# A change to a kernel

A Trainium2 kernel in Tile. Each change is traced through the code before it is run; then its result is given, and at the end why.

## The inputs

The reference program's inputs, by name, type and shape:

~~~text
L0_attn_x: float32 [8, 512, 128]
L0_attn_w_qkv: float32 [384, 128]
L0_attn_w_out: float32 [128, 128]
L0_ffn_ln1_g: float32 [128]
L0_ffn_ln1_b: float32 [128]
L0_ffn_ln2_g: float32 [128]
L0_ffn_ln2_b: float32 [128]
L0_ffn_w_qkv: float32 [128, 384]
L0_ffn_w_o: float32 [128, 128]
L0_ffn_w_gate: float32 [128, 8]
L0_ffn_w1: float32 [8, 128, 512]
L0_ffn_b1: float32 [8, 512]
L0_ffn_w2: float32 [8, 512, 128]
L0_ffn_b2: float32 [8, 128]
~~~

## The kernel

This version passes the check below. Parts that the changes do not touch are left out, as marked.

~~~python
from collections import deque
from contextlib import ExitStack
import concourse.bass as bass
import concourse.tile as tile
from concourse import mybir
from concourse.masks import make_identity
from concourse._compat import with_exitstack
F32 = mybir.dt.float32
I32 = mybir.dt.int32
BF16 = mybir.dt.bfloat16
AF = mybir.ActivationFunctionType
ALU = mybir.AluOpType
AX = mybir.AxisListType
PSUM = bass.MemoryType.PSUM
P = 128
B, S, D = 8, 512, 128
NT = S // P
H, HD = 16, 8
R = 4
HP = 32
E, F = 8, 512
NF = F // P
EPS = 1e-5
NEG = -1e30
SCALE = HD ** -0.5
PHASES = ((0, 7), (7, 8))
RS = B * S + P
ROW = D + 2
NOWHERE = 1 << 20
IN_ORDER = {getattr(mybir.EngineType, e) for e in ("PE", "Activation", "DVE", "Pool")}
AHEAD = 8
LAT = {"PE": 0.21, "ACT": 0.08, "DVE": 0.08, "POOL": 0.08, "SP": 2.5}
OVER = {"ACT": 0.11, "DVE": 0.085, "POOL": 0.05, "SP": 0.0}
TURN = 0.11
SWITCH = {"rf": 0.2, "fr": 0.14, "ff": 0.09}
AHEAD_OF = 5.2
PAIR, ONE = "pair", "one"
AHEAD_MOST = 60.0
LAG_B = 3.8
C_LATE = 3.6
C_FIRST = -2.7
CLOSE = True
LENT = 13
DRAIN, DRAIN_LATE = 0.32, 0.1
RUN = 4.6
class Res:
    def __init__(self, items):
        self.items = list(items)
        self.free = [(0.0, i) for i in range(len(self.items))]
        self.lent = None
    def lend(self, item):
        self.lent = len(self.items)
        self.items.append(item)
        self.free.append((0.0, self.lent))
    def choice(self, op):
        return sorted(f for f in self.free if not (op.late and f[1] == self.lent))
class Banks:
    def __init__(self, tile, n):
        self.tile, self.at = tile, [0.0] * n
    def start(self, t, pairs, ones):
        for s in sorted({t} | {a for a in self.at if a is not None and a > t}):
            if self.choose(s, pairs, ones) is not None:
                return s
        return None
    def choose(self, t, pairs, ones):
        free = [a is not None and a <= t for a in self.at]
        got = []
        for _ in range(pairs):
            i = next((i for i in range(0, len(free), 2) if free[i] and free[i + 1]), None)
            if i is None:
                return None
            free[i] = free[i + 1] = False
            got.append((i, 2))
        for _ in range(ones):
            can = [i for i in range(len(free)) if free[i]]
            if not can:
                return None
            i = min(can, key=lambda i: (free[i ^ 1], i))
            free[i] = False
            got.append((i, 1))
        return got
class Op:
    def __init__(self, eng, dur, fn, deps, due, acq, rel, lane):
        self.eng, self.dur, self.fn, self.due, self.lane = eng, dur, fn, due, lane
        self.acq, self.rel = acq, rel
        self.outs, self.wait, self.ready, self.cont, self.done, self.shape, self.late = [], 0, 0.0, False, False, None, False
        for d in deps:
            if d is not None:
                self.wait += 1
                d.outs.append(self)
class Schedule:
    def __init__(self, banks):
        self.ops, self.held, self.banks = [], {}, banks
    def add(self, eng, dur, fn, deps=(), due=0.0, acq=(), rel=(), lane=None):
        op = Op(eng, dur, fn, deps, due, acq, rel, lane)
        self.ops.append(op)
        return op
    def starts(self, op):
# ... lines 99 to 104 left out
        for res, _ in op.acq:
# ... lines 106 to 112 left out
    def run(self):
# ... lines 114 to 116 left out
        todo = {e: [] for e in LAT}
        left = len(self.ops)
        self.rows = sorted((o for o in self.ops if o.lane is not None), key=lambda o: o.due)
        for op in self.ops:
            if op.wait == 0:
                todo[op.eng].append(op)
        while left:
            best = None
# ... lines 125 to 136 left out
            for o in todo["PE"]:
# ... lines 138 to 142 left out
                if o.lane is None:
                    full.append((max(s, max(lane) + (
                        SWITCH["rf"] if mode == "row" else SWITCH["ff"] * (shape != o.shape))), o))
                else:
                    rows.append((max(s, lane[o.lane] + (SWITCH["fr"] if mode == "full" else 0.0)), o))
            pick = None
            if rows:
# ... lines 150 to 184 left out
            if banks:
                pairs = sum(res is PAIR for res, _ in o.acq)
                for key, (i, n) in zip(banks, self.banks.choose(t, pairs, len(banks) - pairs)):
                    self.held[key] = (n, i)
                    self.banks.at[i : i + n] = [None for _ in range(n)]
# ... lines 190 to 198 left out
            if o.eng == "PE":
# ... lines 200 to 203 left out
                else:
                    if mode == "full":
                        lane = [lane[0] + SWITCH["fr"], lane[1] + SWITCH["fr"]]
                    lane[o.lane] = o.end
                    mode = "row"
# ... lines 209 to 211 left out
            for key in o.rel:
# ... lines 213 to 215 left out
                else:
                    res.free.append((o.end + LAT[o.eng], i))
            for d in o.outs:
                d.wait -= 1
                same = d.eng == o.eng and o.eng in ("DVE", "ACT", "POOL") or (
                    o.eng == "PE" and d.eng == "PE" and o.lane == d.lane)
                d.ready = max(d.ready, o.end + (0.035 * (o.eng != "PE") if same else LAT[o.eng]))
                if d.wait == 0:
                    todo[d.eng].append(d)
            self.span = o.end
    def __getitem__(self, key):
        res, i = self.held[key]
        if isinstance(res, int):
            return self.banks.tile[:, i : i + res] if res > 1 else self.banks.tile[:, i]
        return res.items[i]
# ... lines 231 to 249 left out
):
    nc = tc.nc
    cp = ctx.enter_context(tc.tile_pool(name="const", bufs=1))
    keep = ctx.enter_context(tc.tile_pool(name="keep", bufs=1))
    ps = ctx.enter_context(tc.tile_pool(name="ps", bufs=1, space=PSUM))
    dram = ctx.enter_context(tc.tile_pool(name="dram", bufs=1, space=bass.MemoryType.DRAM))
    psum = ps.tile([P, 8, 512], F32, name="psum")
    w1_sb = keep.tile([P, E * F], F32, name="w1_sb")
# ... lines 258 to 262 left out
    warm = cp.tile([P, 1], F32, name="warm")
    nc.vector.memset(warm, 0.0)
    nc.scalar.activation(warm, warm, AF.Exp)
    ident = cp.tile([P, P], F32, name="ident")
    make_identity(nc, ident)
    masks = cp.tile([P, 2, 4, P], BF16, name="masks")
    eye = cp.tile([P, 4, HP], BF16, name="eye")
    with tc.tile_pool(name="mload", bufs=1) as ml:
        mask_f = ml.tile([P, 2, 4, P], F32, name="mask_f")
        eye_f = ml.tile([P, 4, HP], F32, name="eye_f")
# ... lines 273 to 292 left out
    GT, LT = 0, 1
    kmask = cp.tile([P, 4], F32, name="kmask")
# ... lines 295 to 297 left out
    augp = cp.tile([P, 4], F32, name="augp")
# ... lines 299 to 301 left out
    aug = cp.tile([P, 4], F32, name="aug")
    nc.vector.tensor_scalar(aug, augp, -1.0, None, ALU.mult)
    def aug_of(v):
        return (v + 2) % 4
    rev = cp.tile([P, NT, E], F32, name="rev")
    ebase = cp.tile([P, NT, E], F32, name="ebase")
# ... lines 308 to 310 left out
    nhalf = cp.tile([P, NT], F32, name="nhalf")
    nc.gpsimd.memset(nhalf, -0.5)
    ones = cp.tile([P, P], F32, name="ones")
    nc.gpsimd.memset(ones, 1.0)
    before = cp.tile([P, P], F32, name="before")
# ... lines 316 to 319 left out
    NBMAX = max((b1_ - b0_) * 2 * NT + E - 1 for b0_, b1_ in PHASES)
    iot = cp.tile([P, NBMAX], I32, name="iot")
    nc.gpsimd.iota(iot, pattern=[[1, NBMAX]], base=0, channel_multiplier=0)
    blockno = cp.tile([P, NBMAX], F32, name="blockno")
    nc.vector.tensor_copy(blockno, iot)
    iop = cp.tile([P, 1], I32, name="iop")
    nc.gpsimd.iota(iop, pattern=[[0, 1]], base=0, channel_multiplier=1)
    part = cp.tile([P, 1], F32, name="part")
    nc.vector.tensor_copy(part, iop)
    upto = cp.tile([P, E, E], F32, name="upto")
# ... lines 330 to 334 left out
    blank = cp.tile([P, ROW], F32, name="blank")
# ... lines 336 to 339 left out
    rows = cp.tile([4, P], F32, name="rows")
# ... lines 341 to 344 left out
    lnp = cp.tile([P, 4], F32, name="lnp")
    nc.vector.tensor_copy(lnp, pr[:, 0:4])
    b1_sb = cp.tile([E, F], F32, name="b1_sb")
    nc.scalar.dma_start(b1_sb, b1)
    wg_sb = cp.tile([P, E], F32, name="wg_sb")
    nc.scalar.dma_start(wg_sb, w_gate)
    w_in = [cp.tile([P, 3, D], F32, name=f"w_in{L}") for L in range(2)]
    wo = [cp.tile([P, D], F32, name=f"wo{L}") for L in range(2)]
# ... lines 353 to 358 left out
    w2_sb = keep.tile([P, E * NF * D], F32, name="w2_sb")
    xsum_d = dram.tile([B, S, D], F32, name="xsum_d")
    xs_d, ys_d = [], []
    for i, (b0_, b1_) in enumerate(PHASES):
        xs_d.append(dram.tile([E * RS + P, ROW], F32, name=f"xs{i}"))
        ys_d.append(dram.tile([(b1_ - b0_) * S * 2, D], F32, name=f"ys{i}"))
# ... lines 365 to 367 left out
    def scatter(kind, i, dst, index, src, rows):
        inst = nc.gpsimd.indirect_dma_start(
            dst, bass.IndirectOffsetOnAxis(ap=index, axis=0), src, None,
            bounds_check=rows - 1, oob_is_err=False,
        ).ins
        done = (scattered if kind == "xs" else returned)[i]
        tc.declare_no_dep(inst, group=f"{kind}{i}", reason="distinct rows")
        tc.add_to_no_dep_group(f"{kind}{i}", inst)
        done.append(inst)
    def after_all(inst, done):
        for d in done:
            tc.add_manual_dep(
                inst.ins, d.name,
                mybir.DependencyInfo(mybir.DependencyClass.Sync, mybir.DependencyReason.DATA),
                reason="reads rows that any of them wrote",
            )
    with tc.tile_pool(name="att", bufs=2) as ap, tc.tile_pool(
        name="moe", bufs=2
    ) as mp, tc.manual_schedule(engines=IN_ORDER):
        vbuf = []
        for i in range(2):
            t = ap.tile([P, NT, R, 4, HP], F32, name=f"vbuf{i}", bufs=1)
# ... lines 390 to 395 left out
        for vp in range(2):
            t = ap.tile([P, NT, P], F32, name=f"mxbuf{vp}", bufs=1)
            nc.gpsimd.memset(t, 0.0)
            mxbuf.append(t)
            t = ap.tile([P, 22, 2 * R], F32, name=f"mabuf{vp}", bufs=1)
# ... lines 401 to 403 left out
        add = sch.add
        BIG, SMALL = PAIR, ONE
        PT = [
            Res([ap.tile([P, R, 512], F32, name=f"p{i}_{n}", bufs=1) for n in range(k)])
# ... lines 408 to 411 left out
        def tags(n):
            return Res([None] * n)
        XIN, X1, XH, ACTT, QC, KV = tags(4), tags(4), tags(2), tags(2), tags(3), tags(3)
        VB, OSB, QM, OH, RT, XS, ROWT = (
            tags(2), tags(2), tags(2), tags(3), tags(1), tags(1), tags(2)
        )
        MX, MA = [tags(1) for _ in range(2)], [tags(1) for _ in range(2)]
        xin, x1, actT, osb, qc, kv, vb = {}, {}, {}, {}, {}, {}, {}
        got = {}
# ... lines 421 to 425 left out
        DUR = (30.0, 40.0)
        begin, t = [], 0.0
        for L, _ in sets:
            begin.append(t)
            t += DUR[L]
        END = t
        def transposes(bank, src):
            for t in range(NT):
                nc.tensor.transpose(bank[:, t * P : (t + 1) * P], src[t], ident)
        def norm(key, src, dst, after, due, gap, acq=(), rel=()):
            st = {}
            def stats():
                st["st"] = ap.tile([P, NT, 6], F32, tag="st", name=f"st_{key}", bufs=2)
                for t in range(NT):
                    nc.vector.bn_stats(st["st"][:, t, :], src()[:, t, :])
            def aggr():
                st["mv"] = ap.tile([P, NT, 2], F32, tag="mv", name=f"mv_{key}", bufs=2)
                st["rstd"] = ap.tile([P, NT], F32, tag="rstd", name=f"rstd_{key}", bufs=2)
                for t in range(NT):
                    nc.vector.bn_aggr(st["mv"][:, t, :], st["st"][:, t, :])
                nc.vector.tensor_scalar(st["rstd"], st["mv"][:, :, 1], EPS, None, ALU.add)
            def power():
                nc.gpsimd.tensor_tensor(st["rstd"], st["rstd"], nhalf, ALU.pow)
            def apply(t):
                nc.gpsimd.tensor_scalar(
                    dst(t), src()[:, t, :], st["mv"][:, t, 0:1], st["rstd"][:, t : t + 1],
                    ALU.subtract, ALU.mult,
                )
# ... lines 454 to 462 left out
        def load_x(b):
            def f():
                if b == 0:
                    xin[b] = x0
                    return
                xin[b] = ap.tile([P, NT, D], F32, tag="xin", name=f"xin{b}", bufs=4)
                nc.sync.dma_start(xin[b], x[b].rearrange("(t p) d -> p t d", p=P))
            got["xin", b] = add(
                "SP", 0.1, f, due=b * DUR[0] - 20, acq=[(XIN, ("xin", b))] if b else ()
            )
        def pre(n, L, b):
# ... lines 474 to 477 left out
            else:
                def dst(t):
                    if t == 0:
                        xh[0] = ap.tile([P, NT, D], F32, tag="xh", name=f"xh{b}")
                    return xh[0][:, t, :]
# ... lines 483 to 485 left out
            def turn():
                transposes(sch["pt", n], [src()[:, t, :] for t in range(NT)])
            def evict():
                a = actT[L, b] = ap.tile([P, S], F32, tag="actT", name=f"actT{L}_{b}")
                if L == 0:
                    nc.scalar.copy(a, sch["pt", n])
                else:
                    nc.scalar.activation(
                        a, sch["pt", n], AF.Identity, bias=lnp[:, 1:2], scale=lnp[:, 0:1]
                    )
# ... lines 496 to 498 left out
            def mul(key, c):
                nc.tensor.matmul(sch[key, n], w_in[L][:, c, :], actT[L, b], start=True, stop=True)
            def q_out():
                qc[L, b] = ap.tile([P, S], F32, tag="qc", name=f"qc{L}_{b}", bufs=3)
                nc.scalar.copy(qc[L, b], sch["pq", n])
            def k_out(v):
                if v == 0:
                    kv[L, b] = ap.tile([P, 4, S], F32, tag="kv", name=f"kv{L}_{b}", bufs=3)
                w = aug_of(v)
                nc.scalar.activation(
                    kv[L, b][:, v, :], sch["pk", n], AF.Identity, bias=aug[:, w : w + 1],
                    scale=kmask[:, v : v + 1],
                )
# ... lines 512 to 521 left out
            def val():
                for t in range(NT):
                    nc.tensor.matmul(
                        sch["pv", n][:, t * P : (t + 1) * P], actT[L, b][:, t * P : (t + 1) * P],
                        w_in[L][:, 2, :], start=True, stop=True,
                    )
            def val_out(w):
                if w == 0:
                    vb[n] = sch["vb", n]
                vd = vb[n].rearrange("p t r v c -> p (t r) v c")
                vs = sch["pv", n].rearrange("p (u i w d) -> p u i w d", i=2, w=2, d=HD)
                nc.vector.tensor_copy(vd[:, :, w::2, HD * w : HD * (w + 1)], vs[:, :, :, w, :])
# ... lines 534 to 538 left out
        def a_tiles(L):
            own = [[(q, q * P, q * P, P, vv) for q in range(NT)] for vv in range(2)]
            if L == 0:
                prev = [[(q, (q - 1) * P, (q - 1) * P, P, vv) for q in range(1, NT)]
                        for vv in range(2)]
                return [t for vv in range(2) for t in (
                    ("own", vv, own[vv], GT, NT), ("prev", vv, prev[vv], LT, 3))]
            far = [[(3, 0, 0, 3 * P, vv), (1, 3 * P, 0, P, vv)] for vv in range(2)]
            return [t for vv in range(2) for t in (
                ("own", vv, own[vv], GT, NT), ("far", vv, far[vv], None, 4))] + [
                ("two", None, [(2, 0, 0, 2 * P, 0), (2, 2 * P, 0, 2 * P, 1)], None, 4)]
        def b_tiles(L):
            if L == 0:
                return [t for vv in range(2) for t in (
                    (0, [(0, 0, 0, 2 * P, vv), (1, 2 * P, P, 2 * P, vv)],
                     [(True, [0], 2 * P), (False, [P], 2 * P)]),
                    (1, [(2, 0, 2 * P, 2 * P, vv), (3, 2 * P, 3 * P, P, vv)],
                     [(True, [0, 2 * P], 0), (False, [P], 0)]))]
            return [t for vv in range(2) for t in (
                (0, [(0, 0, 0, 4 * P, vv)], [(True, [0], 0)]),
                (1, [(1, 0, P, 3 * P, vv), (3, 3 * P, 3 * P, P, vv)], [(True, [0, 3 * P], 0)]))] + [
                (2, [(2, 0, 2 * P, 2 * P, 0), (2, 2 * P, 2 * P, 2 * P, 1)], [(True, [0], 2 * P)])]
# ... lines 561 to 599 left out
            def top():
                t = sch[key]
                m = mabuf[vp].rearrange("p n (r c) -> p r n c", c=2)[:, 2 * pr : 2 * pr + 2]
                if what == "two":
                    m, u = m[:, :, 20], t.rearrange("p j (n k) -> p j n k", k=2 * P)
                else:
                    u = t.rearrange("p j (n k) -> p j n k", k=P)[:, :, 0:nb, :]
                    m = m[:, :, {"own": slice(0, 4), "prev": slice(19, 22),
                                 "far": slice(7, 20, 4)}[what], vv]
                nc.vector.tensor_reduce(out=m, in_=u, axis=AX.X, op=ALU.max)
            return add("DVE", {4: 1.23, 3: 0.96}[nb], top, [o], due - 3, rel=[key])
        def p_key(n, vp, m_):
            return ("p", n, vp, m_)
# ... lines 613 to 617 left out
            def go(m):
                blk, c0, o0, pw_, pv = parts[m]
                for j in range(2):
                    r = 2 * pr + j
                    g = slice(HP * r, HP * (r + 1))
                    nc.tensor.matmul(
                        sch[keys[j]][:, c0 : c0 + pw_],
                        kv[L, b][g, 2 * vp + pv, blk * P : (blk + 1) * P],
                        qm[n, vp][g, o0 : o0 + pw_], start=(m == 0), stop=(m == len(parts) - 1),
                    )
# ... lines 628 to 637 left out
            def ex(j):
                nc.scalar.activation(
                    sch[pk_][:, 2 * pr + j, 0:w], sch[keys[j]][:, 0:w], AF.Exp, scale=SCALE
                )
# ... lines 642 to 649 left out
        def select(n, L, vp, m_, deps, due):
# ... lines 651 to 657 left out
                    def f(c0=c0, s=s, dist=dist):
                        pt = sch[pk_]
                        if dist:
                            o_ = pt.rearrange("p r (n k) -> p (r n) k", k=dist)[:, :, c0 : c0 + P]
                        else:
                            o_ = pt[:, :, c0 : c0 + P]
                        nc.gpsimd.affine_select(
                            out=o_, in_=o_, compare_op=ALU.is_ge, fill=0.0, base=0,
                            pattern=[[0, o_.shape[1]], [s, P]], channel_multiplier=-s,
                        )
                    o = add("POOL", 1.1 if dist else 0.64, f, deps if o is None else [o], due)
            return o
        def values_of(n, L, b, vp, m_, due, deps, last):
            tiles = b_tiles(L)
            parts = tiles[m_][1]
            pk_, key = p_key(n, vp, m_), ("po", n, vp)
            o = None
            for m, (kb, c0, q0, w, vv) in enumerate(parts):
                first = m_ == 0 and m == 0
                end = m_ == len(tiles) - 1 and m == len(parts) - 1
                def f(kb=kb, c0=c0, q0=q0, w=w, vv=vv, first=first, end=end):
                    split = L == 0 and vv == 0 and kb > 0 and w > P
                    for o_ in (0, P) if split else (0,):
                        k = P if split else w
                        for r in range(R):
                            nc.tensor.matmul(
                                sch[key][HP * r : HP * (r + 1), q0 + o_ : q0 + o_ + k],
                                vb[n][:, kb, r, 2 * vp + vv, :],
                                sch[pk_][:, r, c0 + o_ : c0 + o_ + k], start=first, stop=end,
                            )
# ... lines 688 to 694 left out
        def pair(n, L, b, vp):
# ... lines 696 to 703 left out
            def mx_view():
                m = mxbuf[vp].rearrange("p q (r c e) -> p q r c e", r=R, c=4)
                return m[:, :, :, a // 8 : a // 8 + 2, 0]
            def top(q):
                m = mabuf[vp].rearrange("p n (r c) -> p r c n", c=2)
                if L == 1 and q == 3:
                    src = m[:, :, :, 3:16:4]
                else:
                    src = m[:, :, :, q : q + 19 : 18]
                nc.vector.tensor_reduce(out=mx_view()[:, q], in_=src, axis=AX.X, op=ALU.max)
# ... lines 714 to 719 left out
            def turn():
                transposes(sch["pm", n, vp], [mxbuf[vp][:, q, :] for q in range(NT)])
            def put():
                qm[n, vp] = ap.tile([P, S], F32, tag="qm", name=f"qm{n}_{vp}")
                nc.vector.tensor_tensor(qm[n, vp], sch["pm", n, vp], qc[L, b], ALU.add)
# ... lines 725 to 742 left out
            def o_out():
                oh[0] = ap.tile([P, S], F32, tag="oh", name=f"oh{n}_{vp}", bufs=3)
                nc.scalar.copy(oh[0], sch["po", n, vp])
            o = add("ACT", 0.59, o_out, [last], t3, acq=[(OH, ("oh", n, vp))],
                    rel=[("po", n, vp)] + ([("vb", n)] if vp == 1 else []))
            def turn_o():
                transposes(sch["tr", n, vp], [oh[0][:, q * P : (q + 1) * P] for q in range(NT)])
            def recip():
                if vp == 0:
                    osb[L, b] = ap.tile([P, NT, D], F32, tag="osb", name=f"osb{L}_{b}")
                u = sch["tr", n, vp].rearrange("p (u c) -> p u c", c=HP)
                rs[0] = ap.tile([P, NT * R, 2, 1], F32, tag="rs", name=f"rs{n}_{vp}")
                nc.vector.reciprocal(rs[0][:, :, :, 0], u[:, :, 16:18])
            def scaled():
                u = sch["tr", n, vp].rearrange("p (u c) -> p u c", c=HP)
                o_ = osb[L, b].rearrange("p q (r v d) -> p (q r) v d", r=R, v=4)
                nc.vector.tensor_tensor(
                    o_[:, :, 2 * vp : 2 * vp + 2, :],
                    u[:, :, 0:16].rearrange("p u (v d) -> p u v d", v=2),
                    rs[0].to_broadcast([P, NT * R, 2, HD]), ALU.mult,
                )
# ... lines 764 to 772 left out
        def project(n, L, b, resid, due, rel):
            oT, r = {}, {}
            def turn():
                transposes(sch["pj", n], [osb[L, b][:, t, :] for t in range(NT)])
            def evict():
                oT[0] = ap.tile([P, S], F32, tag="oh", name=f"oT{n}", bufs=3)
                nc.scalar.copy(oT[0], sch["pj", n])
            def mul():
                for t in range(NT):
                    nc.tensor.matmul(
                        sch["py", n][:, t * P : (t + 1) * P], oT[0][:, t * P : (t + 1) * P], wo[L],
                        start=True, stop=True,
                    )
            def plus():
                r[0] = ap.tile([P, NT, D], F32, tag="r", name=f"r{n}", bufs=1)
                nc.vector.tensor_tensor(
                    r[0].rearrange("p t d -> p (t d)"), sch["py", n],
                    resid().rearrange("p t d -> p (t d)"), ALU.add,
                )
# ... lines 792 to 798 left out
        def post0(n, b, due):
            o, r = project(n, 0, b, lambda: xin[b], due, [("xin", b)] if b else [])
            def dst(t):
                if t == 0:
                    x1[b] = ap.tile([P, NT, D], F32, tag="x1", name=f"x1_{b}", bufs=4)
                return x1[b][:, t, :]
            got["x1", b] = norm(f"o{b}", lambda: r[0], dst, [o], due + 5, 1.5,
                                acq=[(X1, ("x1", b))], rel=[("r", n)])
        run_of, row = {}, {}
        def post1(n, b, due):
            o, r = project(n, 1, b, lambda: x1[b], due, [])
            xsum = {}
            def total():
                xsum[0] = ap.tile([P, NT, D], F32, tag="xsum", name=f"xsum{b}", bufs=1)
                nc.gpsimd.tensor_tensor(xsum[0], x1[b], r[0], ALU.add)
            def store():
                nc.sync.dma_start(xsum_d[b].rearrange("(t p) d -> p t d", p=P), xsum[0])
            s = add("POOL", 1.27, total, [o], due + 8, acq=[(XS, ("xs", b))], rel=[("x1", b)])
            s = got["stored", b] = add("SP", 0.1, store, [s], due + 9, rel=[("xs", b)])
            def dst(t):
                if t == 0:
                    row[b] = ap.tile([P, 2, NT, ROW], F32, tag="row", name=f"row{b}")
                return row[b][:, 0, t, 0:D]
# ... lines 822 to 824 left out
            def turn():
                transposes(sch["pt1", n], [row[b][:, 0, t, 0:D] for t in range(NT)])
            def evict():
                xT[0] = ap.tile([P, S], F32, tag="actT", name=f"xfT{b}")
                nc.scalar.activation(
                    xT[0], sch["pt1", n], AF.Identity, bias=lnp[:, 3:4], scale=lnp[:, 2:3]
                )
# ... lines 832 to 839 left out
        def gating(n, b, xT, after, copied, due):
            ph = phase_of[b]
            T = {}
            def g(nm, *w):
                T[nm] = ap.tile([P, *w], F32, tag=nm, name=f"{nm}{b}", bufs=1)
                return T[nm]
            def bc(t):
                return t.to_broadcast([P, NT, E])
            def logits():
                for t in range(NT):
                    nc.tensor.matmul(
                        sch["pl", n][:, t * E : (t + 1) * E], xT[0][:, t * P : (t + 1) * P], wg_sb,
                        start=True, stop=True,
                    )
            ch = []
            def on(dur, f):
                ch.append((dur, f))
            def run(after, due, gap, acq=(), rel=()):
                o = after
                for i, (dur, f) in enumerate(ch):
                    o = add("DVE", dur, f, o if isinstance(o, list) else [o], due + gap * i,
                            rel=rel if i == 0 else ())
                ch.clear()
                return o
            V = nc.vector
            def ex():
                nc.scalar.activation(g("pr", NT, E), T["lg"], AF.Exp)
            def dest():
                for k in range(2):
                    nc.gpsimd.iota(
                        row[b][:, k, :, D].bitcast(I32), pattern=[[2 * P, NT]],
                        base=2 * S * (b - PHASES[ph][0]) + k, channel_multiplier=2,
                    )
            def places():
                pp = sch["pp", n]
                nc.tensor.matmul(
                    pp[:, 0 : NT * E], before, T["both"].rearrange("p t e -> p (t e)"), start=True,
                    stop=False,
                )
                nc.tensor.matmul(
                    pp[:, 0 : NT * E], ones, run_of[ph][:, 0:NT].rearrange("p t e -> p (t e)"),
                    start=False, stop=True,
                )
# ... lines 883 to 919 left out
            def seen0():
                seen = T["seen"] = ap.tile([P, NT + 1, E], F32, tag="seen", name=f"seen{b}")
                if b == PHASES[ph][0]:
                    V.memset(seen[:, 0], 0.0)
                else:
                    V.tensor_copy(seen[:, 0], run_of[ph][:, NT])
                run_of[ph] = seen
# ... lines 927 to 942 left out
            for k in range(2):
                on(0.2, lambda k=k: V.tensor_tensor(
                    T["hits"][:, k], T["hits"][:, k], T["at"][:, 0], ALU.mult))
            on(0.22, lambda: V.tensor_reduce(
                out=g("posf", 2, NT).rearrange("p k t -> p (k t)"),
                in_=T["hits"].rearrange("p k t e -> p (k t) e"), axis=AX.X, op=ALU.add))
            def pos():
                T["pos"] = ap.tile([P, 2, NT], I32, tag="pos", name=f"pos{b}")
                V.tensor_copy(T["pos"], T["posf"])
            on(0.2, pos)
            o = got["gated"] = run([o, m], due + 14, 0.5, rel=[("pp", n)])
            for i in range(2 * NT):
                t, k = divmod(i, 2)
                o = add("POOL", 1.28, lambda t=t, k=k: scatter(
                    "xs", ph, xs_d[ph], T["pos"][:, k, t : t + 1], row[b][:, k, t, :], E * RS + P
                ), [o], due + 17 + i)
            done = add("SP", 2.0, lambda: None, [o], due + 20, rel=[("row", b)])
            got["sent", b] = o
            if b == PHASES[ph][1] - 1:
                table(n, ph, o, due + 17)
        tables = {}
        def table(n, ph, after, due):
            NB, M = (PHASES[ph][1] - PHASES[ph][0]) * 2 * NT + E - 1, (
                PHASES[ph][1] - PHASES[ph][0]) * NT
            T = {}
            def g(nm, *w, dt=F32, kept=False):
                T[nm] = mp.tile(
                    [P, *w], dt, tag=f"{nm}{ph}" if kept else nm, name=f"{nm}_{ph}", bufs=1
                )
                return T[nm]
            def counts():
                nc.tensor.matmul(
                    sch["pcnt", ph][:, 0:E], ones, run_of[ph][:, NT], start=True, stop=True
                )
            def tails():
                cnt = g("cnt", E, 1)
                nc.vector.tensor_copy(cnt[:, :, 0], sch["pcnt", ph][:, 0:E])
                tail, taili = g("tail", E), g("taili", E, dt=I32)
                nc.vector.scalar_tensor_tensor(
                    tail, cnt[:, :, 0], part[:, 0:1], ebase[:, 0], ALU.add, ALU.add
                )
                nc.vector.tensor_copy(taili, tail)
            def split():
                cnt, more, nb = T["cnt"], g("more", E, M), g("nb", 1, E)
                nc.vector.scalar_tensor_tensor(
                    more, blockno[:, 0:M].rearrange("p (o m) -> p o m", o=1).to_broadcast([P, E, M]),
                    float(P), cnt.to_broadcast([P, E, M]), ALU.mult, ALU.is_lt,
                )
                nc.vector.tensor_reduce(out=nb[:, 0], in_=more, axis=AX.X, op=ALU.add)
                acc, ends = g("acc", E, E), g("ends", 1, E)
                nc.vector.tensor_tensor(acc, upto, nb.to_broadcast([P, E, E]), ALU.mult)
                nc.vector.tensor_reduce(out=ends[:, 0], in_=acc, axis=AX.X, op=ALU.add)
            def owner():
                nb, ends = T["nb"], T["ends"]
                ind, indn = g("ind", NB, E), g("indn", NB, E)
                nc.vector.tensor_tensor(
                    ind, ends.to_broadcast([P, NB, E]),
                    blockno[:, 0:NB].rearrange("p (j o) -> p j o", o=1).to_broadcast([P, NB, E]),
                    ALU.is_le,
                )
                nc.vector.tensor_tensor(indn, ind, nb.to_broadcast([P, NB, E]), ALU.mult)
                ej, sj = g("ej", NB), g("sj", NB)
                nc.vector.tensor_reduce(out=ej, in_=ind, axis=AX.X, op=ALU.add)
                nc.vector.tensor_reduce(out=sj, in_=indn, axis=AX.X, op=ALU.add)
            def addresses():
                ej, sj, rj = T["ej"], T["sj"], g("rj", NB)
                nc.vector.tensor_tensor(sj, blockno[:, 0:NB], sj, ALU.subtract)
                nc.vector.tensor_scalar(rj, ej, float(RS), None, ALU.mult)
                nc.vector.scalar_tensor_tensor(rj, sj, float(P), rj, ALU.mult, ALU.add)
                rji = g("rji", NB, dt=I32, kept=True)
                nc.vector.tensor_scalar(rj, rj, float(E * RS), None, ALU.min)
                nc.vector.tensor_copy(rji, rj)
                nc.vector.tensor_scalar(ej, ej, float(E - 1), None, ALU.min)
                eji = g("eji", NB, dt=I32, kept=True)
                nc.vector.tensor_scalar(sj, ej, float(F), None, ALU.mult)
                nc.vector.tensor_copy(eji, sj)
                bji = g("bji", NB, dt=I32, kept=True)
                nc.vector.tensor_scalar(sj, ej, float(D), None, ALU.mult)
                nc.vector.tensor_copy(bji, sj)
                nc.vector.tensor_scalar(
                    g("oh", NB), ej, part[:, 0:1], None, ALU.is_equal
                )
            def biases():
                for c in range(NF):
                    nc.tensor.matmul(
                        sch["pb", ph][:, c * NB : (c + 1) * NB], b1_sb[:, c * P : (c + 1) * P],
                        T["oh"][0:E], start=True, stop=True,
                    )
            def bias_out():
                bias = g("bias", NF, NB, kept=True)
                nc.scalar.copy(bias.rearrange("p c j -> p (c j)"), sch["pb", ph][:, 0 : NF * NB])
                tables[ph] = T["rji"], T["eji"], T["bji"], bias
            o = add("PE", 0.2, counts, [got["gated"]], due, acq=[(SMALL, ("pcnt", ph))])
            o = add("DVE", 0.5, tails, [o], due + 1, rel=[("pcnt", ph)])
            s = after
            for e in range(E):
                s = add("POOL", 1.28, lambda e=e: scatter(
                    "xs", ph, xs_d[ph], T["taili"][:, e : e + 1], blank, E * RS + P
                ), [o, s], due + 9 + e)
            got["filled", ph] = s
            o = add("DVE", 1.2, split, [o], due + 2)
            o = add("DVE", 1.6, owner, [o], due + 3)
            o = add("DVE", 2.0, addresses, [o], due + 4)
            o = add("PE", 0.7, biases, [o], due + 5, acq=[(SMALL, ("pb", ph))])
            got["table", ph] = add("ACT", 0.4, bias_out, [o], due + 6, rel=[("pb", ph)])
        PEng, DVng, SPng = (
            mybir.EngineType.PE, mybir.EngineType.DVE, mybir.EngineType.SP
        )
        XB, MXT, MY, GB = tags(AHEAD + 4), tags(3), tags(3), tags(3)
        WC = Res([w1_sb[:, i * F : (i + 1) * F] for i in range(E)])
        xb, xT, eo, gb, hT = {}, {}, {}, {}, {}
        def block(k, ph, j, due):
            tag = ("e", k)
            def load():
                rji = tables[ph][0]
                r = nc.values_load(
                    rji[0:1, j : j + 1], engines=(SPng,), min_val=0, max_val=E * RS,
                    skip_runtime_bounds_check_because="the table is clipped",
                )
                xb[k] = mp.tile([P, ROW], F32, tag="xb", name=f"xb{k}", bufs=AHEAD + 4)
                after_all(nc.sync.dma_start(xb[k], xs_d[ph][bass.ds(r, P)]), scattered[ph])
            def turn_x():
                eo[k] = nc.values_load(
                    tables[ph][1][0:1, j : j + 1], engines=(PEng,), min_val=0, max_val=(E - 1) * F,
                    skip_runtime_bounds_check_because="the table is clipped",
                )
                nc.tensor.transpose(sch["mx", k][:, 0:P], xb[k][:, 0:D], ident)
            def x_out():
                xT[k] = mp.tile([P, P], F32, tag="mxT", name=f"mxT{k}", bufs=3)
                nc.vector.tensor_scalar(
                    xT[k], sch["mx", k][:, 0:P], lnp[:, 2:3], lnp[:, 3:4], ALU.mult, ALU.add
                )
            def fetch():
                r = nc.values_load(
                    tables[ph][2][0:1, j : j + 1], engines=(SPng,), min_val=0, max_val=(E - 1) * D,
                    skip_runtime_bounds_check_because="the table is clipped",
                )
                nc.sync.dma_start(sch["wc", k], w1.rearrange("e d f -> (e d) f")[bass.ds(r, D)])
            def second():
                r = nc.values_load(
                    tables[ph][2][0:1, j : j + 1], engines=(DVng,), min_val=0, max_val=(E - 1) * D,
                    skip_runtime_bounds_check_because="the table is clipped",
                )
                gb[k] = mp.tile([P, D], F32, tag="gb", name=f"gb{k}", bufs=3)
                nc.vector.tensor_scalar(
                    gb[k], got["b2"][:, bass.ds(r, D)], xb[k][:, D + 1 : D + 2], None, ALU.mult
                )
            def up():
                x_, w_ = xT.pop(k), sch["wc", k]
                for c in range(NF):
                    nc.tensor.matmul(
                        sch["mh", k][:, c * P : (c + 1) * P], w_[:, c * P : (c + 1) * P], x_,
                        start=True, stop=True,
                    )
            def gelu(c):
                if c == 0:
                    hT[k] = ap.tile([P, F], F32, tag="qc", name=f"hT{k}", bufs=3)
                nc.scalar.activation(
                    hT[k][:, c * P : (c + 1) * P], sch["mh", k][:, c * P : (c + 1) * P],
                    AF.Gelu_apprx_tanh, bias=tables[ph][3][:, c, j : j + 1], scale=1.0,
                )
            def down():
                h, py = hT.pop(k), sch["my", k]
                for c in range(NF):
                    nc.tensor.matmul(
                        py[:, 0:D], h[:, c * P : (c + 1) * P], w2_sb[:, bass.ds(eo[k] + c * D, D)],
                        start=(c == 0), stop=(c == NF - 1),
                    )
            def y_out():
                got["y", k] = mp.tile([P, D], F32, tag="my", name=f"my{k}", bufs=3)
                nc.vector.scalar_tensor_tensor(
                    got["y", k], sch["my", k][:, 0:D], xb[k][:, D + 1 : D + 2], gb.pop(k), ALU.mult,
                    ALU.add,
                )
            def back():
                n = (PHASES[ph][1] - PHASES[ph][0]) * S * 2
                scatter("ys", ph, ys_d[ph], xb.pop(k)[:, D : D + 1].bitcast(I32), got["y", k], n)
            x_ = add("SP", 0.3, load, [got["table", ph], got["filled", ph]],
                     due - 14, acq=[(XB, ("xb", k))])
            o = add("PE", 0.2, turn_x, [x_, got.get(("turned", k - 1))], due - 5,
                    acq=[(SMALL, ("mx", k)), (MXT, ("mxT", k))])
            got["turned", k] = o
            o = add("DVE", 0.35, x_out, [o], due - 4, rel=[("mx", k)])
            w_ = add("SP", 0.3, fetch, [got["table", ph], got["weights"]], due - 14,
                     acq=[(WC, ("wc", k))])
            g_ = add("DVE", 0.75, second, [x_, got["weights"]], due - 3, acq=[(GB, ("gb", k))])
            o = add("PE", 0.86, up, [o, w_], due, acq=[(SMALL, ("mh", k)), (QC, ("hT", k))],
                    rel=[("mxT", k), ("wc", k)])
            us = [
                add("ACT", 0.37, lambda c=c: gelu(c), [o], due + 3 + 0.01 * c,
                    rel=[("mh", k)] if c == NF - 1 else ())
                for c in range(NF)
            ]
            for u in us:
                u.shape = "gelu"
            o = add("PE", 0.86, down, us, due + 3.5, acq=[(SMALL, ("my", k)), (MY, ("yt", k))], rel=[("hT", k)])
            o = add("DVE", 0.35, y_out, [o, g_], due + 4, rel=[("my", k), ("gb", k)])
            o = add("POOL", 1.28, back, [o], due + 6)
            d = add("SP", 0.0, lambda: None, [o], due + 6, rel=[("yt", k), ("xb", k)])
            got["back", k] = o
        def finish(b, after, due):
            ph = phase_of[b]
            r0 = (b - PHASES[ph][0]) * S * 2
            T = {}
            def first():
                T["r"] = ap.tile([P, NT, D], F32, tag="xin", name=f"fr{b}", bufs=4)
                nc.sync.dma_start(T["r"], xsum_d[b].rearrange("(t p) d -> p t d", p=P))
            def rows_(h):
                T[h] = ap.tile([P, 2, 2, D], F32, tag="oh", name=f"yl{b}_{h}", bufs=3)
                after_all(nc.sync.dma_start(
                    T[h], ys_d[ph][r0 + h * S : r0 + (h + 1) * S].rearrange(
                        "(t p k) d -> p t k d", p=P, k=2
                    )
                ), returned[ph])
            def plus(h, k):
                rh = T["r"][:, 2 * h : 2 * h + 2]
                (nc.gpsimd, nc.vector)[k].tensor_tensor(rh, rh, T[h][:, :, k, :], ALU.add)
            def stats():
                T["st"] = ap.tile([P, NT, 6], F32, tag="st", name=f"st_f{b}", bufs=2)
                for t in range(NT):
                    nc.vector.bn_stats(T["st"][:, t, :], T["r"][:, t, :])
            def aggr():
                T["mv"] = ap.tile([P, NT, 2], F32, tag="mv", name=f"mv_f{b}", bufs=2)
                T["rstd"] = ap.tile([P, NT], F32, tag="rstd", name=f"rstd_f{b}", bufs=2)
                for t in range(NT):
                    nc.vector.bn_aggr(T["mv"][:, t, :], T["st"][:, t, :])
                nc.vector.tensor_scalar(T["rstd"], T["mv"][:, :, 1], EPS, None, ALU.add)
            def power():
                nc.gpsimd.tensor_tensor(T["rstd"], T["rstd"], nhalf, ALU.pow)
            def apply(t):
                r = T["r"]
                nc.vector.tensor_scalar(
                    r[:, t, :], r[:, t, :], T["mv"][:, t, 0:1], T["rstd"][:, t : t + 1],
                    ALU.subtract, ALU.mult,
                )
            def store():
                nc.sync.dma_start(out[b].rearrange("(t p) d -> p t d", p=P), T["r"])
            f = add("SP", 0.1, first, [got["stored", b]], due, acq=[(XIN, ("fr", b))])
            ps_ = []
            for h in range(2):
                o = add("SP", 0.1, lambda h=h: rows_(h), [after, f], due, acq=[(OH, ("yl", b, h))])
                o = add("POOL", 0.8, lambda h=h: plus(h, 0), [o, f], due + 4)
                ps_.append(add("DVE", 0.42, lambda h=h: plus(h, 1), [o], due + 5,
                               rel=[("yl", b, h)]))
            o = add("DVE", 0.86, stats, ps_, due + 6)
            o = add("DVE", 0.6, aggr, [o], due + 7)
            o = add("POOL", 1.05, power, [o], due + 8)
            for t in range(NT):
                o = add("DVE", 0.27, lambda t=t: apply(t), [o], due + 9)
            add("SP", 0.1, store, [o], due + 10, rel=[("fr", b)])
        def late_weights():
            nc.tensor.transpose(sch["pw2", 0][:, 0:P], w0[:, 3, :], ident)
        def wo_out():
            nc.vector.tensor_copy(wo[0], sch["pw2", 0][:, 0:P])
        def second_bias():
            t = ap.tile([P, 4, S], F32, tag="kv", name="b2_sb", bufs=3)
            got["b2"] = t.rearrange("p v s -> p (v s)")[:, 0 : E * D]
            nc.sync.dma_start(
                got["b2"], b2.rearrange("(o e) d -> o (e d)", o=1).to_broadcast([P, E * D])
            )
        def experts_weights():
            nc.sync.dma_start(
                w2_sb.rearrange("p (e c d) -> p e c d", e=E, c=NF),
                w2.rearrange("e (c p) d -> p e c d", p=P),
            )
            for d in xs_d:
                nc.scalar.dma_start(d[E * RS : E * RS + P], blank)
        VB.items = vbuf
        o = add("PE", TURN, late_weights, (), 8.0, acq=[(SMALL, ("pw2", 0))])
        got["wo"] = add("DVE", 0.3, wo_out, [o], 9.0, rel=[("pw2", 0)])
        for b in range(B):
            load_x(b)
        for n, (L, b) in enumerate(sets):
            pre(n, L, b)
            for vp in range(2):
                due = pair(n, L, b, vp)
            (post0, post1)[L](n, b, due)
        lent.append(got["stage"])
        o = add("SP", 0.1, experts_weights, lent, END - 60.0)
        o = add("SP", 1.0, second_bias, [o], END - 50.0, acq=[(KV, "b2")])
        got["weights"] = add("SP", 8.0, lambda: None, [o], END - 60.0)
        k, due = 0, END + 14.0
        for ph, (b0, b1_) in enumerate(PHASES):
            N = (b1_ - b0) * 2 * NT + E - 1
            for j in range(N):
                block(k, ph, j, due)
                k, due = k + 1, due + 2.0
            for i, b in enumerate(range(b0, b1_)):
                finish(b, got["back", k - 1], due + (8 + 5 * i if ph == 0 else 8))
        sch.run()
_INS = [
    'L0_attn_x', 'L0_attn_w_qkv', 'L0_attn_w_out', 'L0_ffn_ln1_g', 'L0_ffn_ln1_b',
    'L0_ffn_ln2_g', 'L0_ffn_ln2_b', 'L0_ffn_w_qkv', 'L0_ffn_w_o', 'L0_ffn_w_gate',
    'L0_ffn_w1', 'L0_ffn_b1', 'L0_ffn_w2', 'L0_ffn_b2',
]
_OUTS = [((8, 512, 128), 'float32')]
def kernel(**inputs):
    import numpy as _np
    import concourse.bacc as _bacc
    import concourse.tile as _tile
    from concourse import mybir as _mybir
    from concourse.bass_utils import run_bass_kernel_spmd as _run
    nc = _bacc.Bacc("TRN2", target_bir_lowering=False, num_devices=1)
    arrays, args = {}, []
    for name in _INS:
        a = _np.ascontiguousarray(inputs[name])
        arrays[f"in_{name}_dram"] = a
        args.append(nc.dram_tensor(f"in_{name}_dram", a.shape, _mybir.dt.from_np(a.dtype), kind="ExternalInput").ap())
    for i, (shape, dtype) in enumerate(_OUTS):
        dt = _mybir.dt.from_np(_np.dtype(dtype))
        args.append(nc.dram_tensor(f"out_{i}_dram", shape, dt, kind="ExternalOutput").ap())
    with _tile.TileContext(nc) as tc:
        attn_moe_kernel(tc, *args)
    r = _run(nc, [arrays], core_ids=[0])
    got = tuple(r.results[0][f"out_{i}_dram"] for i in range(len(_OUTS)))
    return got[0]
~~~

## The check

Each version is built for the chip and then run in the instruction-level simulator with its race detector on. The run must end, and the outputs must be finite and agree with the reference within bounds. A version can fail by a data race, a semaphore race, a deadlock, NaN or inf, wrong values, a read of memory that it has not written, or a refusal by the build. The simulator fills memory that was never written with NaN and refuses most reads of bytes that still belong to an earlier tile. Tile gives a tile its slot at its first write; tiles of one tag take their slots in the order in which the code first writes them, while other ready work may be reordered; a deadlock over slots is found when the kernel is built. The race detector takes semaphore waits and drains, with what follows from them, as order. Queue order serves between TensorE's matmuls and transposes, except in the row-tile case below; on another engine it does not order a compute instruction's write after an earlier compute instruction's read, whatever the distance. It also counts as data races, when nothing orders them, two engines on one PSUM bank and 32-partition quadrant, reads included; two matmuls from different row tiles of one tiling mode into one bank and quadrant; and two Pool instructions in which different Q7 cores both read or both write the same 16 partitions, the cores being counted from each operand's start partition. A wait on an engine's compute instruction covers its earlier compute instructions. Most reads of SBUF or PSUM bytes last written under another tensor's name are refused, padding included.

## Change 1, to the kernel above

~~~diff
--- before.py
+++ after.py
@@ -23,7 +23,7 @@
 EPS = 1e-5
 NEG = -1e30
 SCALE = HD ** -0.5
-PHASES = ((0, 7), (7, 8))
+PHASES = ((0, 6), (6, 8))
 RS = B * S + P
 ROW = D + 2
 NOWHERE = 1 << 20
@@ -1140,60 +1140,68 @@
             o = add("POOL", 1.28, back, [o], due + 6)
             d = add("SP", 0.0, lambda: None, [o], due + 6, rel=[("yt", k), ("xb", k)])
             got["back", k] = o
-        def finish(b, after, due):
+        def finish(b, h, after, due, room):
             ph = phase_of[b]
-            r0 = (b - PHASES[ph][0]) * S * 2
-            T = {}
+            r0 = (b - PHASES[ph][0]) * S * 2 + h * S
+            T, HT_ = {}, NT // 2
             def first():
-                T["r"] = ap.tile([P, NT, D], F32, tag="xin", name=f"fr{b}", bufs=4)
-                nc.sync.dma_start(T["r"], xsum_d[b].rearrange("(t p) d -> p t d", p=P))
-            def rows_(h):
-                T[h] = ap.tile([P, 2, 2, D], F32, tag="oh", name=f"yl{b}_{h}", bufs=3)
+                T["r"] = ap.tile([P, HT_, D], F32, tag="xin", name=f"fr{b}_{h}", bufs=4)
+                nc.sync.dma_start(
+                    T["r"], xsum_d[b, h * S // 2 : (h + 1) * S // 2].rearrange("(t p) d -> p t d", p=P)
+                )
+            def rows_():
+                T["y"] = room() if room else ap.tile(
+                    [P, HT_, 2, D], F32, tag="oh", name=f"yl{b}_{h}", bufs=3
+                )
                 after_all(nc.sync.dma_start(
-                    T[h], ys_d[ph][r0 + h * S : r0 + (h + 1) * S].rearrange(
-                        "(t p k) d -> p t k d", p=P, k=2
-                    )
+                    T["y"], ys_d[ph][r0 : r0 + S].rearrange("(t p k) d -> p t k d", p=P, k=2)
                 ), returned[ph])
-            def plus(h, k):
-                rh = T["r"][:, 2 * h : 2 * h + 2]
-                (nc.gpsimd, nc.vector)[k].tensor_tensor(rh, rh, T[h][:, :, k, :], ALU.add)
+            def plus(k):
+                (nc.gpsimd, nc.vector)[k].tensor_tensor(T["r"], T["r"], T["y"][:, :, k, :], ALU.add)
             def stats():
-                T["st"] = ap.tile([P, NT, 6], F32, tag="st", name=f"st_f{b}", bufs=2)
-                for t in range(NT):
+                T["st"] = ap.tile([P, HT_, 6], F32, tag="fst", name=f"st_f{b}_{h}", bufs=6)
+                T["mv"] = ap.tile([P, HT_, 2], F32, tag="fmv", name=f"mv_f{b}_{h}", bufs=6)
+                T["rstd"] = ap.tile([P, HT_], F32, tag="frstd", name=f"rstd_f{b}_{h}", bufs=6)
+                T["nm"] = ap.tile([P, HT_], F32, tag="fnm", name=f"nm{b}_{h}", bufs=6)
+                for t in range(HT_):
                     nc.vector.bn_stats(T["st"][:, t, :], T["r"][:, t, :])
-            def aggr():
-                T["mv"] = ap.tile([P, NT, 2], F32, tag="mv", name=f"mv_f{b}", bufs=2)
-                T["rstd"] = ap.tile([P, NT], F32, tag="rstd", name=f"rstd_f{b}", bufs=2)
-                for t in range(NT):
+                for t in range(HT_):
                     nc.vector.bn_aggr(T["mv"][:, t, :], T["st"][:, t, :])
                 nc.vector.tensor_scalar(T["rstd"], T["mv"][:, :, 1], EPS, None, ALU.add)
             def power():
-                nc.gpsimd.tensor_tensor(T["rstd"], T["rstd"], nhalf, ALU.pow)
+                nc.gpsimd.tensor_tensor(T["rstd"], T["rstd"], nhalf[:, 0:HT_], ALU.pow)
+            def shift():
+                nc.vector.scalar_tensor_tensor(
+                    T["nm"], T["mv"][:, :, 0], -1.0, T["rstd"], ALU.mult, ALU.mult
+                )
             def apply(t):
                 r = T["r"]
-                nc.vector.tensor_scalar(
-                    r[:, t, :], r[:, t, :], T["mv"][:, t, 0:1], T["rstd"][:, t : t + 1],
-                    ALU.subtract, ALU.mult,
+                nc.scalar.activation(
+                    r[:, t, :], r[:, t, :], AF.Identity, bias=T["nm"][:, t : t + 1],
+                    scale=T["rstd"][:, t : t + 1],
                 )
             def store():
-                nc.sync.dma_start(out[b].rearrange("(t p) d -> p t d", p=P), T["r"])
-            f = add("SP", 0.1, first, [got["stored", b]], due, acq=[(XIN, ("fr", b))])
-            ps_ = []
-            for h in range(2):
-                o = add("SP", 0.1, lambda h=h: rows_(h), [after, f], due, acq=[(OH, ("yl", b, h))])
-                o = add("POOL", 0.8, lambda h=h: plus(h, 0), [o, f], due + 4)
-                ps_.append(add("DVE", 0.42, lambda h=h: plus(h, 1), [o], due + 5,
-                               rel=[("yl", b, h)]))
-            o = add("DVE", 0.86, stats, ps_, due + 6)
-            o = add("DVE", 0.6, aggr, [o], due + 7)
-            o = add("POOL", 1.05, power, [o], due + 8)
-            for t in range(NT):
-                o = add("DVE", 0.27, lambda t=t: apply(t), [o], due + 9)
-            add("SP", 0.1, store, [o], due + 10, rel=[("fr", b)])
+                nc.sync.dma_start(
+                    out[b, h * S // 2 : (h + 1) * S // 2].rearrange("(t p) d -> p t d", p=P), T["r"]
+                )
+            f = add("SP", 0.4, first, [got["stored", b]], due, acq=[(XIN, ("fr", b, h))])
+            o = add("SP", 0.4, rows_, [after, f], due,
+                    acq=() if room else [(OH, ("yl", b, h))])
+            o = add("POOL", 0.5, lambda: plus(0), [o, f], due + 4)
+            o = add("DVE", 0.28, lambda: plus(1), [o], due + 5,
+                    rel=() if room else [("yl", b, h)])
+            o = add("DVE", 0.85, stats, [o], due + 6)
+            o = add("POOL", 1.05, power, [o], due + 7)
+            o = add("DVE", 0.15, shift, [o], due + 8)
+            o = [add("ACT", 0.3, lambda t=t: apply(t), [o], due + 8 + 0.01 * t) for t in range(HT_)]
+            add("SP", 0.4, store, o, due + 9, rel=[("fr", b, h)])
         def late_weights():
             nc.tensor.transpose(sch["pw2", 0][:, 0:P], w0[:, 3, :], ident)
         def wo_out():
             nc.vector.tensor_copy(wo[0], sch["pw2", 0][:, 0:P])
+        rooms = []
+        def last_rows():
+            rooms.append(ap.tile([P, 4, S], F32, tag="kv", name="rooms", bufs=3))
         def second_bias():
             t = ap.tile([P, 4, S], F32, tag="kv", name="b2_sb", bufs=3)
             got["b2"] = t.rearrange("p v s -> p (v s)")[:, 0 : E * D]
@@ -1227,8 +1235,17 @@
             for j in range(N):
                 block(k, ph, j, due)
                 k, due = k + 1, due + 2.0
-            for i, b in enumerate(range(b0, b1_)):
-                finish(b, got["back", k - 1], due + (8 + 5 * i if ph == 0 else 8))
+            last = ph == len(PHASES) - 1
+            if last:
+                got["room"] = add("SP", 0.0, last_rows, [got["back", k - 1]], due,
+                                  acq=[(KV, "last")])
+            for i in range(2 * (b1_ - b0)):
+                finish(
+                    b0 + i // 2, i % 2, got["room" if last else ("back", k - 1)],
+                    due + 8 + (0.0 if last else 2.5 * i),
+                    (lambda i=i: rooms[0][:, i].rearrange("p (t k d) -> p t k d", k=2, d=D))
+                    if last else None,
+                )
         sch.run()
 _INS = [
     'L0_attn_x', 'L0_attn_w_qkv', 'L0_attn_w_out', 'L0_ffn_ln1_g', 'L0_ffn_ln1_b',
~~~

### Trace

**1. The diff, in order.**
- `PHASES` becomes `((0, 6), (6, 8))`. Every size taken from it moves: `NBMAX`, `NB`, `M`, `ys_d`, the reset of `seen`, and where `table` runs.
- `finish` now handles half a batch. Its `fr` tile is `[P, 2, D]` in tag `xin`. Its rows go to tag `oh` or to a slice from `room()`. The new tags are `fst`, `fmv`, `frstd`, `fnm`, six buffers each. The normalise moves from DVE to ACT through `nm`.
- `last_rows` makes a `kv` tile named `rooms`.
- The end loop calls `finish` 2·(b1−b0) times. For the last phase it adds a `got["room"]` op, which takes a `KV` tag.

**2. Block counts.** Do the new phase sizes still cover the worst case?
- Phase 0 has 6·512·2 = 6144 rows, so at most 48 + 7 = 55 blocks, and `NB` = 6·2·4 + 7 = 55.
- Phase 1 gives 16 + 7 = 23. `NBMAX` = 55 covers both slices of `blockno`.
- One expert gets at most 3072 rows in phase 0, which is 24 blocks, and `M` = 24. In phase 1 it is 1024 rows and `M` = 8.
- `pb` needs 4·55 = 220 fp32 columns, inside one 512-column bank.
- `ys_d` has 6144 and 2048 rows. `dest` uses `base=2 * S * (b - PHASES[ph][0]) + k`, so b = 7 covers 1024..2047.

The sizes agree.

**3. The running counts.** `seen0` does `memset` when `b == PHASES[ph][0]`, now b = 6, and copies `run_of[ph][:, NT]` at b = 7. Parts of `gating` are left out, but these lines are printed.

`seen` has the pool's two buffers, so batch 7 reuses batch 5's slot, and `counts` of phase 0 now reads batch 5's tile. Can `seen0` of batch 7 be placed before that read? `counts` depends only on `got["gated"]` of batch 5, with due about +17. Batch 7's gating belongs to a layer-1 set two batches on, and each set is 30 or 40 long. The body of `run` that picks is partly left out, but due order puts `counts` far ahead, and Tile makes the later write wait for it. No failure is shown.

**4. Table tiles used twice.** `tail`, `taili`, `more`, `ind` and others have `bufs=1` across phases. Phase 1's writes follow phase 0's reads by two batches instead of one, and Tile orders the reuse. `rji`, `eji`, `bji`, `bias` carry the phase in their tags, so both phases keep theirs.

**5. Half indexing.** For h = 0 the slice of `xsum_d[b]` is 0:256, for h = 1 it is 256:512. `(t p) d` with p = 128 gives t = 2, matching `[P, HT_, D]`. `r0` adds `h * S` = 512, and `r0 : r0 + S` as `(t p k)` with k = 2 gives t = 2. Token 256h + 128t + p owns rows 2·token + k, which is what `dest` writes. `out` uses the same halves, so all sixteen stores together cover each row once.

**6. The norm arithmetic.** `shift` computes (mean · −1.0) · rstd. `apply` is Identity with scale `rstd` and bias `nm`, giving r·rstd − mean·rstd. The Trainium skill's page "ScalarE: Activation LUTs" gives func(scale·in + bias), with `[128,1]` pointer operands allowed. Both operands are `[P, 1]` slices in SBUF. `power` uses `nhalf[:, 0:HT_]`, shape `[P, 2]`, as `rstd` is. In-place `r[:, t, :]` on ACT is element by element.

**7. First writes of the new tiles.** `fst` is written by `bn_stats` before `bn_aggr`. `fmv` is filled for t = 0, 1 before `shift`. `frstd` is written by the `EPS` add, then `power`. `nm` is declared in `stats` but first written in `shift`, before `apply`. `add` chains stats → power → shift → two applies → store, and `deps=o` is the list of both applies. Inside the comprehension `[o]` is still the shift op, because the name is rebound only after the list is built.

**8. Six buffers for sixteen halves.** Could the DVE queue reach a seventh `stats` before the first `shift`? Each half holds an `XIN` tag from `first` until `store`, and there are four. So at most four halves lie between these points, and their dues are ordered. With dues 2.5 apart in phase 0 and four halves in phase 1, a half overtaken six times is not to be expected.

**9. Resource cycles.**
- `XIN`: a `first` depends on `got["stored", b]` and may take a tag early. Could it starve `load_x`? `load_x` has due `b * DUR[0] - 20`, far below `first`'s due of about END + 130 or more. The choice code of `run` and `starts` is left out, so this rests on due order.
- Firsts that wait on `after` hold no tag that a block needs: blocks take XB, MXT, MY, GB, QC, WC and banks.
- `OH`: taken only after `after`, released by `plus(1)`.
- `KV`: three tags, one kept by `b2` for good. The last op asks after every attention set has given its tags back, so one is free.

None closes a loop on the printed lines.

**10. The `rooms` tile.** `[P, 4, S]` with i = 0..3, since 2·(8−6) = 4. Each `[:, i]` has 512 elements, viewed as t·k·d = 2·2·128. `rows_` depends on `got["room"]`, so `rooms[0]` exists when the lambda runs. Is a byte read before it is written under this name? Each half's DMA fills its whole slice, and `plus` reads only that slice. The slot comes at the first of these DMAs, and Tile holds it for the former tile's readers. Even if it were `b2_sb`'s slot, its readers, the `second` ops, precede the end of the blocks.

**11. Rows read from DRAM.** `after_all(..., returned[ph])` adds a synced edge per scatter emitted so far. `got["room"]` follows `back` of k−1. Could an earlier `back` still be unplaced? Blocks are chained by `turned`, and their `y_out` and `back` have rising dues, so earlier ones come first. In phase 0 the op `after` is `back` of block 54, with 55 entries by then. The edge waits for the DMAs themselves.

**12. Pool and PSUM rules.** The Pool adds start at partition 0 and stay core for core. `finish` touches no PSUM. DVE's add follows Pool's through `[o]`, and Tile supplies the semaphores.

**13. Space.** The new tags add under about 1 KiB per partition. `ind`, `indn`, `more`, `iot`, `blockno` and four `NB` tiles shrink by 832 bytes. Growth is small, and the total cannot be formed.

**14. Weighing.** Nothing printed leads to a failure. The riskiest new access is the DMA into the `kv` tile `rooms`, closed by `acq=[(KV, "last")]` after `got["back", k - 1]` and by full writing of each slice. What remains is the unseen placement code, mainly `XIN` tags and the `seen` slot. The forecast is that the version will pass.

Verdict before the run: it passes the check (chance of passing: 82 in 100).

### Result

The version passed the check.

## Why change 1 passed

A near version deadlocked:

~~~text
DeadlockException: Deadlock detected!
Tile mv_f7_0_12588 (needed by I-12593, InstBNStatsAggregate from kernel.py::1169) is waiting for a slot of tag 'mv' of pool 'att' (bufs=2); all of that tag's slots are held by mv_f6_0_12564, mv_f6_1_12579.
If the tiles on a line above must be live at the same time, raise bufs= for their tag or give some of them another tag.
  line 1271, in kernel: with _tile.TileContext(nc) as tc:
~~~

From that version to this one:

~~~diff
--- before.py
+++ after.py
@@ -1160,8 +1160,8 @@
                 (nc.gpsimd, nc.vector)[k].tensor_tensor(T["r"], T["r"], T["y"][:, :, k, :], ALU.add)
             def stats():
-                T["st"] = ap.tile([P, HT_, 6], F32, tag="st", name=f"st_f{b}_{h}", bufs=2)
-                T["mv"] = ap.tile([P, HT_, 2], F32, tag="mv", name=f"mv_f{b}_{h}", bufs=2)
-                T["rstd"] = ap.tile([P, HT_], F32, tag="rstd", name=f"rstd_f{b}_{h}", bufs=2)
-                T["nm"] = ap.tile([P, HT_], F32, tag="nm", name=f"nm{b}_{h}", bufs=2)
+                T["st"] = ap.tile([P, HT_, 6], F32, tag="fst", name=f"st_f{b}_{h}", bufs=6)
+                T["mv"] = ap.tile([P, HT_, 2], F32, tag="fmv", name=f"mv_f{b}_{h}", bufs=6)
+                T["rstd"] = ap.tile([P, HT_], F32, tag="frstd", name=f"rstd_f{b}_{h}", bufs=6)
+                T["nm"] = ap.tile([P, HT_], F32, tag="fnm", name=f"nm{b}_{h}", bufs=6)
                 for t in range(HT_):
                     nc.vector.bn_stats(T["st"][:, t, :], T["r"][:, t, :])
~~~

The risk lies in how long `T["mv"]` lives. `stats` first writes it with `bn_aggr`, and its last reader is `shift`, which waits for `power` on Pool. In the last phase all four halves get the same due, and `stats` (due + 6) sorts before `shift` (due + 8), so the DVE can be given several halves' `stats` before the first `shift`. The schedule's tags do not count these statistics tiles.

The near version gave tag `mv` two buffers. Its message shows the outcome: `mv_f7_0_12588`, needed by an `InstBNStatsAggregate`, waits while `mv_f6_0_12564` and `mv_f6_1_12579` hold both slots. Likely the two `shift` ops that would free them stood later in the fixed DVE order.

Now `tag="fmv"` has `bufs=6`, and `fst`, `frstd`, `fnm` likewise. A half keeps an `XIN` tag from `first` to `rel=[("fr", b, h)]` on `store`, and `tags(4)` allows four. At most four `fmv` tiles are therefore live, under six slots.

The deciding rule, from the message, is that tiles which must be live at once need that many slots of their tag. The old `finish` had two `mv` buffers too, but made one tile per batch and spaced phase 0 by `5 * i`; its last phase had one batch.

On a chip. No chip run of this version is shown, and a pass in the simulator leaves that open.

The trace in hindsight. The forecast was right. Step 8 decided it: "Each half holds an `XIN` tag from `first` until `store`, and there are four", so six slots suffice. Its added remark on dues was not needed.

One remark is false: step 8 says of the halves that "their dues are ordered", but in the last phase `(0.0 if last else 2.5 * i)` gives all four the same due; the bound of four tags does not rest on it. Recounted: 55 and 23 blocks, 220 columns and 832 bytes hold.

Step 14 ranked `rooms` as riskiest, while the near run broke on the statistics tag. Steps 3, 9 and 11 lean on left-out placement code, and step 9 also on unseen `KV` releases. The pass settles the doubts about the `seen` slot, starvation of `XIN` and room in memory for this build.

To carry over. When work is split into smaller pieces under a fixed engine order, count how many pieces can have written a tile before its first last reader is placed, and check that the tag's `bufs` covers the count that other held resources allow.
